# A change to a kernel

A Trainium2 kernel in raw Bass. Each change is traced through the code before it is run; then its result is given, and at the end why.

## The inputs

From the reference program:

~~~python
kernel_name = 'mk_flamingo_gated_d2_seqx_r8_b98d10'
~~~

The reference program's inputs, by name, type and shape:

~~~text
x: float32 [32, 128, 128]
ctx_1024: float32 [32, 128, 128]
g_xattn: float32 [2]
g_ffn: float32 [2]
L0_xattn_Wq: float32 [128, 128]
L0_xattn_bq: float32 [128]
L0_xattn_Wk: float32 [128, 128]
L0_xattn_bk: float32 [128]
L0_xattn_Wv: float32 [128, 128]
L0_xattn_bv: float32 [128]
L0_xattn_Wo: float32 [128, 128]
L0_xattn_bo: float32 [128]
L0_ffn_ln_scale: float32 [128]
L0_ffn_ln_bias: float32 [128]
L0_ffn_attn_w: float32 [128, 128]
L0_ffn_attn_b: float32 [128]
L0_ffn_gate_w: float32 [8, 128]
L0_ffn_w1: float32 [8, 128, 512]
L0_ffn_b1: float32 [8, 512]
L0_ffn_w2: float32 [8, 512, 128]
L0_ffn_b2: float32 [8, 128]
L0_ffn_next_w: float32 [128, 128]
L0_ffn_next_b: float32 [128]
L1_xattn_Wq: float32 [128, 1024]
L1_xattn_Wk: float32 [128, 1024]
L1_xattn_Wv: float32 [128, 1024]
L1_xattn_Wo: float32 [1024, 128]
L1_xattn_bo: float32 [128]
L1_ffn_router_w: float32 [8, 128]
L1_ffn_gate_w: float32 [8, 352, 128]
L1_ffn_up_w: float32 [8, 352, 128]
L1_ffn_down_w: float32 [8, 128, 352]
~~~

## The kernel

This version passes the check below. Parts that the changes do not touch are left out, as marked.

~~~python
from contextlib import ExitStack
import numpy as np
import concourse.bass as bass
from concourse import mybir
ALU = mybir.AluOpType
ACT = mybir.ActivationFunctionType
F32 = mybir.dt.float32
F16 = mybir.dt.float16
BF16 = mybir.dt.bfloat16
I32 = mybir.dt.int32
AX = mybir.AxisListType
P = 128
B = 32
PAIRS = B // 2
# ... lines 15 to 18 left out
E = 8
H0 = 4
# ... lines 21 to 34 left out
def both_products(nc, out, pairs, start=True, stop=True):
    last = None
    for n, (lhsT, rhs) in enumerate(pairs):
        last = nc.tensor.matmul(out, lhsT, rhs, start=start and n == 0, stop=stop and n == len(pairs) - 1,
                                skip_group_check=True)
    return last
class Setup:
    pass
def prepare(nc, ctx, normed, raw, A, k):
    def sb(name, shape, dt=F32):
        return ctx.enter_context(nc.sbuf_tensor(name, shape, dt))
    k.x_sb = sb("x_sb", [P, B + AHEAD, ROW])
    k.ctx_sb = sb("ctx_sb", [P, B + 3, P])
    k.cT = sb("cT", [P, 2, B + 2, P], F16)
    k.cT_hi, k.cT_lo = k.cT[:, 0], k.cT[:, 1]
    k.ident = sb("ident", [P, P])
# ... lines 51 to 53 left out
    k.stack_sel = sb("stack_sel", [P, 4, H, 4, D0], F16)
    k.w0T_hi = sb("w0T_hi", [P, 3, P], F16)
    k.w0T_lo = sb("w0T_lo", [P, 3, P], F16)
# ... lines 57 to 60 left out
    k.attn_wT = sb("attn_wT", [P, P])
    k.next_wT = sb("next_wT", [P, P])
    k.ffn_cols = sb("ffn_cols", [P, 4])
    k.b1 = sb("b1", [P, E, H0])
    k.b2 = sb("b2", [P, E])
    k.w1 = sb("w1", [P, E, H0 * P])
    k.w2 = sb("w2", [P, E, H0, P])
    k.M = sb("M", [P, 2, H, P], F16)
    k.M_hi, k.M_lo = k.M[:, 0], k.M[:, 1]
    k.w_hi = sb("w_hi", [P, SPLIT], F16)
    k.w_lo = sb("w_lo", [P, SPLIT], F16)
# ... lines 72 to 83 left out
    k.ffn0_landed = ctx.enter_context(nc.semaphore("ffn0_landed"))
    k.norms = Norms(nc, normed, k)
    k.pick_strip = k.norms.shared[:, 1, 1].rearrange("p u n -> p (u n)").bitcast(BF16).rearrange("p (j n) -> p j n", j=4)
# ... lines 87 to 89 left out
    k.norms.xn = k.w_raw[:, 0:8 * P].rearrange("p (w s u n) -> p w s u n", w=2, s=2, u=2)
# ... lines 91 to 99 left out
    with ExitStack() as tmp:
        def tb(name, shape, dt=F32):
            return tmp.enter_context(nc.sbuf_tensor(name, shape, dt))
        def sem(name):
            return tmp.enter_context(nc.semaphore(name))
# ... lines 105 to 110 left out
        names = "small_landed g_landed tg_ready zeroed const_ready moved_ready split_hi numbered centred".split()
        small_landed, g_landed, tg_ready, zeroed, const_ready, moved_ready, split_hi, numbered, centred = map(sem, names)
        with nc.Block() as block:
# ... lines 114 to 131 left out
            def _(pool):
                nc.gpsimd.memset(k.ident[:, :], 0.0).then_inc(const_ready, 1)
                nc.gpsimd.iota(numbers[:, :], pattern=[[P, B]], base=0, channel_multiplier=1).then_inc(numbered, 1)
                pool.wait_ge(const_ready, 1)
                nc.gpsimd.affine_select(out=k.ident[:, :], in_=k.ident[:, :], compare_op=ALU.not_equal, fill=1.0,
# ... lines 137 to 159 left out
            def _(pe):
                pe.wait_ge(const_ready, 2)
                pe.wait_ge(small_landed, 16 * 7)
                for n in range(6):
                    nc.tensor.transpose(banks[n][:, 0:P], small[:, n, :], k.ident[:, :]).then_inc(moved_ready, 1)
                pe.wait_ge(centred, 3)
                nc.tensor.transpose(banks[6][:, 0:E], router_c[:, :], k.ident[0:E, 0:E]).then_inc(moved_ready, 1)
            @block.vector
            def _(dve):
# ... lines 169 to 184 left out
                nc.vector.tensor_scalar(router_c[:, :], router[:, :], router_bn[:, 6:7], None, ALU.subtract).then_inc(centred, 1)
# ... lines 186 to 188 left out
                for n in range(3):
                    dve.wait_ge(split_hi, n + 1)
                    nc.vector.tensor_tensor(k.w0T_lo[:, n, :], banks[n][:, 0:P], k.w0T_hi[:, n, :], ALU.subtract).then_inc(split_hi, 1)
# ... lines 192 to 194 left out
                nc.vector.tensor_copy(k.attn_wT[:, :], banks[4][:, 0:P]).then_inc(split_hi, 1)
                nc.vector.tensor_copy(k.next_wT[:, :], banks[5][:, 0:P]).then_inc(split_hi, 1)
# ... lines 197 to 213 left out
def load_weights(nc, sp, A, k):
# ... lines 215 to 221 left out
    for n, name in enumerate(("L0_ffn_ln_scale", "L0_ffn_ln_bias", "L0_ffn_attn_b", "L0_ffn_next_b")):
        sp.dma_start(k.ffn_cols[:, n:n + 1], column(A[name])).then_inc(k.ffn0_landed, 16)
        ffn0 += 16
    sp.dma_start(k.w1[:, :, :], A["L0_ffn_w1"].rearrange("e d h -> d e h")).then_inc(k.ffn0_landed, 16)
    sp.dma_start(k.w2[:, :, :, :].rearrange("p e c n -> p (e c) n"),
                 A["L0_ffn_w2"].rearrange("e (c p) n -> p (e c) n", p=P)).then_inc(k.ffn0_landed, 16)
    with nc.allow_non_contiguous_dma(reason="small bias columns"):
        sp.dma_start(k.b1[:, :, :].rearrange("p e c -> p (e c)"),
                     A["L0_ffn_b1"].rearrange("e (c p) -> p (e c)", p=P)).then_inc(k.ffn0_landed, 16)
        sp.dma_start(k.b2[:, :], A["L0_ffn_b2"].rearrange("e p -> p e")).then_inc(k.ffn0_landed, 16)
# ... lines 232 to 238 left out
def load_rows(nc, sp, k, i, landed, before=None):
# ... lines 240 to 247 left out
class Norms:
    def __init__(self, nc, ctx, k):
        def sb(name, shape):
            return ctx.enter_context(nc.sbuf_tensor("n_" + name, shape, F32))
        def sem(name):
            return ctx.enter_context(nc.semaphore("n_" + name))
# ... lines 254 to 261 left out
        self.primed, self.bn_done, self.stats_ready, self.var_ready, self.rstd_ready, self.ready = map(
            sem, "primed bn_done stats_ready var_ready rstd_ready ready".split())
# ... lines 264 to 269 left out
    def statistics(self, dve, g, w, wait=True):
# ... lines 271 to 281 left out
    def deviations(self, pool, g, w, wait=True):
        pool.wait_ge(self.var_ready, 2 * g + 2)
        if wait:
            pool.wait_ge(self.ready, 4 * (g - 1))
        self.nc.gpsimd.tensor_tensor(self.rstd[:, w, :, :], self.var[:, w, :, :], self.half[:, :, :], ALU.pow).then_inc(self.rstd_ready, 1)
    def normalised(self, dve, g, w):
        dve.wait_ge(self.rstd_ready, g + 1)
        for s in range(2):
            for u in range(2):
                self.nc.vector.tensor_scalar(self.xn[:, w, s, u, :], self.x(2 * g + u), self.stats[:, w, u, 0:1], self.rstd[:, w, s, u:u + 1],
                                             ALU.subtract, ALU.mult).then_inc(self.ready, 1)
def normalise(nc, pool, stats, x_b, out, work, s, count):
    nc.gpsimd.tensor_tensor(work[:, 0:1], stats[:, 1:2], work[:, 3:4], ALU.add).then_inc(s, 1)
    nc.gpsimd.tensor_tensor(out, x_b, stats[:, 0:1].broadcast_to([P, P]), ALU.subtract).then_inc(s, 1)
# ... lines 296 to 299 left out
def first_attention(nc, A, k):
# ... lines 301 to 304 left out
    with ExitStack() as ctx:
        def sb(name, shape, dt=F32):
            return ctx.enter_context(nc.sbuf_tensor("l0_" + name, shape, dt))
        def sem(name):
            return ctx.enter_context(nc.semaphore("l0_" + name))
# ... lines 310 to 314 left out
        xn = k.norms.shared[:, 0]
        bias_row = sb("bias_row", [P, P])
        T_hi = sb("T_hi", [P, P], F16)
        T_lo = sb("T_lo", [P, P], F16)
        qk_hi = sb("qk_hi", [P, 2, 2, P], F16)
        qk_lo = sb("qk_lo", [P, 2, 2, P], F16)
        stack = sb("stack", [P, DEEP, 2, 4, P], F16)
        V = sb("V", [P, 2, H, G])
        neg_max = k.norms.shared[:, 1, 0]
# ... lines 324 to 328 left out
        heads_out, headsT = (k.norms.shared[:, 0, w, 1, :] for w in range(2))
# ... lines 330 to 332 left out
        names = ("primed bn_done stats_ready norm_step xn_ready cT_hi_ready cT_ready bias_added T_moved T_hi_ready T_lo_ready qk_done qk_hi_ready "
                 "qk_lo_ready v_done V_ready q_stacked k_stacked stack_q stack_k scored max_ready maxT_moved maxT_ready shifted "
                 "exp_done pv_done sums_ready sums_moved inv_ready heads_ready heads_moved headsT_ready projected x_done tokens_landed w_hi_ready").split()
        (primed, bn_done, stats_ready, norm_step, xn_ready, cT_hi_ready, cT_ready, bias_added, T_moved, T_hi_ready, T_lo_ready, qk_done, qk_hi_ready,
         qk_lo_ready, v_done, V_ready, q_stacked, k_stacked, stack_q, stack_k, scored, max_ready, maxT_moved, maxT_ready, shifted,
         exp_done, pv_done, sums_ready, sums_moved, inv_ready, heads_ready, heads_moved, headsT_ready, projected, x_done, tokens_landed, w_hi_ready) = map(sem, names)
        def row(t, n):
            return t[:, bass.ds(n, 1), 0:P].rearrange("p a n -> p (a n)")
        def every_step(engine, step):
            for n in range(FIRST, DEEP * LOOP[0]):
                step(n, n, lambda ahead, n=n: 0 <= n + ahead < B)
            with engine.Fori(*LOOP) as i:
# ... lines 345 to 350 left out
        def folded_lo(dve, n):
            dve.wait_ge(k.M_hi_ready, n + 1)
            nc.vector.scalar_tensor_tensor(out=k.M_lo[:, there(n), :], in0=k.fold_bank[n][:, :].rearrange("p (h n) -> p h n", h=4), scalar=k.tg[:, 1:2],
                                           in1=k.M_hi[:, there(n), :], op0=ALU.mult, op1=ALU.subtract).then_inc(k.M_lo_ready, 1)
        k.folded_lo = folded_lo
        with nc.Block() as block:
            @block.sync
            def _(sp):
                for n in range(1, LOADS):
                    load_tokens(sp, A, k, n, tokens_landed)
                k.ffn0_total = load_weights(nc, sp, A, k)
# ... lines 362 to 365 left out
            def _(dve):
# ... lines 367 to 383 left out
                def transposed_lo(n):
                    dve.wait_ge(T_hi_ready, n + 1)
                    nc.vector.tensor_tensor(T_lo[:, :], front_bank[:, 0:P], T_hi[:, :], ALU.subtract).then_inc(T_lo_ready, 1)
                def projected_lo(n, s):
                    dve.wait_ge(qk_hi_ready, 2 * n + 2)
                    for m in range(2):
                        nc.vector.scalar_tensor_tensor(out=qk_lo[:, s % 2, m, :], in0=front_bank[:, (2 + m) * P:(3 + m) * P],
                                                       scalar=k.bias0[:, m:m + 1], in1=qk_hi[:, s % 2, m, :],
                                                       op0=ALU.add, op1=ALU.subtract).then_inc(qk_lo_ready, 1)
# ... lines 393 to 416 left out
                def add_to_x(n):
                    dve.wait_ge(projected, n + 1)
                    dve.wait_ge(bias_added, n + 1)
                    nc.vector.tensor_tensor(row(k.x_sb, n), misc_bank[:, 2 * P:3 * P], row(k.x_sb, n), ALU.add).then_inc(x_done, 1)
                def step(n, s, live):
                    if live(3):
                        transposed_lo(n + 3)
                    if live(-3):
                        add_to_x(n - 3)
# ... lines 426 to 445 left out
                    if isinstance(n, int):
                        if n == 0:
                            k.norms.prime()
                        if n in (B - 4, B - 3):
                            dve.wait_ge(k.norms.primed, 2)
                            k.norms.statistics(dve, n - B + 4, n - B + 4, wait=False)
                        if n in (B - 2, B - 1):
                            k.norms.normalised(dve, n - B + 2, n - B + 2)
                        if n in (B - 1, B):
                            k.norms.statistics(dve, n - B + 3, (n - B + 3) % 2)
# ... lines 456 to 459 left out
            def _(pool):
                pool.wait_ge(primed, 7)
                def step(n, s, live):
# ... lines 463 to 466 left out
                    if s + 5 >= 2:
                        pool.wait_ge(T_moved, b - 1)
# ... lines 469 to 471 left out
                    nc.gpsimd.tensor_tensor(row(k.cT_lo, b), row(k.ctx_sb, b), row(k.cT_hi, b), ALU.subtract).then_inc(cT_ready, 1)
# ... lines 473 to 475 left out
                def split(c):
                    some = bass.ds(c * SPLIT_STEP, SPLIT_STEP)
                    nc.gpsimd.tensor_copy(k.w_hi[:, some], k.w_raw[:, some]).then_inc(w_hi_ready, 1)
                    pool.wait_ge(w_hi_ready, c + 1)
                    nc.gpsimd.tensor_tensor(k.w_lo[:, some], k.w_raw[:, some], k.w_hi[:, some], ALU.subtract)
# ... lines 481 to 483 left out
                with pool.Fori(SPLIT_FROM // DEEP, SPLIT_TO // DEEP) as i:
                    for s in range(DEEP):
                        step(DEEP * i + s, DEEP + s, lambda ahead: True)
                        split(DEEP * i + s - SPLIT_FROM)
                pool.wait_ge(k.norms.primed, 2)
                for g in range(4):
                    k.norms.deviations(pool, g, g % 2, wait=g > 1)
            @block.scalar
            def _(act):
# ... lines 493 to 495 left out
                def transposed_hi(n):
                    act.wait_ge(T_moved, n + 1)
                    nc.scalar.activation(T_hi[:, :], front_bank[:, 0:P], ACT.Copy).then_inc(T_hi_ready, 1)
                def projected_hi(n, s):
                    act.wait_ge(qk_done, n + 1)
                    for m in range(2):
                        nc.scalar.activation(qk_hi[:, s % 2, m, :], front_bank[:, (2 + m) * P:(3 + m) * P], ACT.Identity,
                                             bias=k.bias0[:, m:m + 1]).then_inc(qk_hi_ready, 1)
                def stacked(n, s, m, done, ready):
                    act.wait_ge(done, n + 1)
                    nc.scalar.activation(stack[:, s % DEEP, m].rearrange("p j n -> p (j n)"), stack_bank[:, :], ACT.Copy).then_inc(ready, 1)
# ... lines 507 to 509 left out
                def sums_out(n):
                    act.wait_ge(pv_done, n + 1)
                    nc.scalar.activation(sums[:, :], sum_bank[:, :], ACT.Copy).then_inc(sums_ready, 1)
# ... lines 513 to 530 left out
                for n in range(4):
                    act.wait_ge(k.folded, n // 2 + 1)
                    nc.scalar.activation(k.M_hi[:, there(n), :], k.fold_bank[n][:, :].rearrange("p (h n) -> p h n", h=4), ACT.Identity, scale=k.tg[:, 1:2])\
                        .then_inc(k.M_hi_ready, 1)
            @block.tensor
            def _(pe):
                def transpose(n, s):
                    pe.wait_ge(xn_ready, n + 1)
                    if s >= 1:
                        pe.wait_ge(qk_lo_ready, 2 * n)
                    if s >= 4:
                        pe.wait_ge(V_ready, n - 3)
                    nc.tensor.transpose(front_bank[:, 0:P], xn[:, s % 2, 0, :], k.ident[:, :]).then_inc(T_moved, 1)
                def project(n, beside):
# ... lines 545 to 547 left out
                    for m, (hi, lo) in enumerate(((T_hi[:, :], T_lo[:, :]), (row(k.cT_hi, n), row(k.cT_lo, n)))):
                        last = both_products(nc, front_bank[:, (2 + m) * P:(3 + m) * P],
                                             [(v[:, m, :], t) for v, t in ((k.w0T_hi, hi), (k.w0T_lo, hi), (k.w0T_hi, lo))])
                    last.then_inc(qk_done, 1)
                def project_values(n, s, beside):
# ... lines 553 to 557 left out
                    last = both_products(nc, front_bank[:, P:2 * P], [(row(t, n), v[:, 2, :]) for v, t in
                                                                      ((k.w0T_hi, k.cT_hi), (k.w0T_lo, k.cT_hi), (k.w0T_hi, k.cT_lo))])
                    last.then_inc(v_done, 1)
                def stack_up(n, s, m, done):
# ... lines 562 to 565 left out
                    for j in range(4):
                        sel = [k.stack_sel[:, 2 * m + part, 4 * j:4 * j + 4].rearrange("p h c d -> p (h c d)") for part in range(2)]
                        last = both_products(nc, stack_bank[:, j * P:j * P + P], [(sel[0], qk_hi[:, s % 2, m, :]), (sel[1], qk_lo[:, s % 2, m, :])])
                    last.then_inc(done, 1)
                def score_by_query(n, s, unit):
                    if unit == 0:
                        pe.wait_ge(stack_k, n + 1)
                    if s >= 1 or unit:
                        pe.wait_ge(max_ready, R * n + 2 * unit)
                    for j in range(4):
                        for r in (2 * unit, 2 * unit + 1):
# ... lines 577 to 580 left out
                def transpose_maxima(n, s, beside):
                    if not beside:
                        pe.wait_ge(max_ready, R * n + R)
                    if s >= 3:
                        pe.wait_ge(x_done, n - 2)
                    nc.tensor.transpose(misc_bank[:, 0:P], neg_max[:, s % 2, :], k.ident[:, :]).then_inc(maxT_moved, 1)
                def score_by_key(n, s, unit):
                    if unit == 0:
                        pe.wait_ge(maxT_ready, n + 1)
                    pe.wait_ge(exp_done, R * n + R + 2 * unit)
                    for j in range(4):
                        for r in (2 * unit, 2 * unit + 1):
# ... lines 593 to 595 left out
                    for j in range(4):
                        for r in (2 * unit, 2 * unit + 1):
# ... lines 598 to 610 left out
                def transpose_sums(n):
                    pe.wait_ge(sums_ready, n + 1)
                    for j in range(4):
                        last = nc.tensor.transpose(sum_bank[:, j * P:j * P + P], sums[:, j * P:j * P + P], k.ident[:, :])
                    last.then_inc(sums_moved, 1)
                def transpose_heads(n, s, beside):
                    pe.wait_ge(heads_ready, n + 1)
                    if not beside and s >= 1:
                        pe.wait_ge(x_done, n)
                    nc.tensor.transpose(misc_bank[:, P:2 * P], heads_out[:, :], k.ident[:, :]).then_inc(heads_moved, 1)
                def project_heads(n):
                    pe.wait_ge(headsT_ready, n + 1)
                    nc.tensor.matmul(misc_bank[:, 2 * P:3 * P], headsT[:, :], k.wo0[:, :], start=True, stop=True).then_inc(projected, 1)
                def fold(u):
                    for t in range(4):
                        for half in range(2):
                            some = slice(HD1 * half, HD1 * half + HD1)
                            last = nc.tensor.matmul(k.fold_bank[2 * u + half][:, t * P:t * P + P], k.wvT[some, 4 * u + t, :], k.wo1[some, 4 * u + t, :],
                                                    start=True, stop=True, tile_position=(HD1 * half, 0))
                    last.then_inc(k.folded, 1)
                def step(n, s, live):
                    if live(1):
                        score_by_query(n + 1, s + 1, 0)
                    if live(-1):
                        score_by_key(n - 1, s - 1, 1)
                    if live(0):
                        transpose_maxima(n, s, live(1))
                    if live(-2):
                        transpose_sums(n - 2)
                    if isinstance(n, int) and n == B:
                        pe.wait_ge(k.late_landed, 16 * 2)
                        fold(0)
                    if isinstance(n, int) and n == B + 1:
                        fold(1)
                    if live(0):
                        project_values(n, s, live(3))
                    if live(2):
                        stack_up(n + 2, s + 2, 0, q_stacked)
                    if live(3):
                        project(n + 3, live(0))
                    if live(1):
                        score_by_query(n + 1, s + 1, 1)
                    if live(0):
                        score_by_key(n, s, 0)
                    if live(2):
                        stack_up(n + 2, s + 2, 1, k_stacked)
                    if live(-2):
                        transpose_heads(n - 2, s - 2, live(0))
                    if live(-1):
                        weigh(n - 1, s - 1, live(0))
                    if live(4):
                        transpose(n + 4, s + 4)
                    if live(-2):
                        project_heads(n - 2)
                for n in range(WARM_UP):
                    nc.tensor.matmul(sum_bank[:, :], k.pick_half[:, 0, :], k.pick_half[:, 0:4, :].rearrange("p h n -> p (h n)"),
                                     start=True, stop=True)
                every_step(pe, step)
def first_ffn(nc, A, k, norms):
    with ExitStack() as ctx:
        def sb(name, shape, dt=F32):
            return ctx.enter_context(nc.sbuf_tensor("f0_" + name, shape, dt))
        def sem(name):
            return ctx.enter_context(nc.semaphore("f0_" + name))
# ... lines 675 to 688 stand in the diff
            def _(sp):
                for c, (c0, rows) in enumerate(CHUNKS):
                    sp.dma_start(k.downT[0:rows, c, :, :].rearrange("p e n -> p (e n)"), A["L1_ffn_down_w"][c0:c0 + rows, :]).then_inc(k.down_landed, 16)
# ... lines 692 to 698 stand in the diff
                    nc.vector.tensor_copy(znT[:, w, 0, :], t_bank[:, 0:2 * P]).then_inc(T_ready, 1)
                    nc.vector.tensor_scalar(znT[:, w, 1, :], t_bank[:, 2 * P:4 * P], k.ffn_cols[:, 0:1], k.ffn_cols[:, 1:2],
                                            ALU.mult, ALU.add).then_inc(T_ready, 1)
# ... lines 702 to 707 stand in the diff
                    dve.wait_ge(back_done, g + 1)
                    for u in range(2):
                        nc.vector.scalar_tensor_tensor(out=norms.x(2 * g + u), in0=attn_bank[:, (2 + u) * P:(3 + u) * P], scalar=k.tg[:, 2:3],
                                                       in1=norms.x(2 * g + u), op0=ALU.mult, op1=ALU.add).then_inc(x_done, 1)
                k.folded_lo(dve, 2)
                transposed(0, 0)
                k.folded_lo(dve, 3)
# ... lines 715 to 733 stand in the diff
                nc.scalar.activation(unit[:, 1:2], unit[:, 0:1], ACT.Gelu)
                act.wait_ge(k.ffn0_landed, k.ffn0_total)
                def hidden(g, e):
                    for c in range(H0):
# ... lines 738 to 752 stand in the diff
                def transpose(g, w):
                    pe.wait_ge(norms.ready, 4 * g + 4)
                    for s in range(2):
# ... lines 756 to 791 stand in the diff
        def sb(name, shape, dt=F32):
            return ctx.enter_context(nc.sbuf_tensor("l1_" + name, shape, dt))
        def sem(name):
            return ctx.enter_context(nc.semaphore("l1_" + name))
        carrier = sb("carrier", [P, 3])
        taker = sb("taker", [P, 8])
        bn = sb("bn", [P, 2, 6])
        stats = sb("stats", [P, 2, 2])
        work = sb("work", [P, 2, 4])
        xn = sb("xn", [P, 2, P])
        bias_row = sb("bias_row", [P, P])
        T_hi = sb("T_hi", [P, P], F16)
        T_lo = sb("T_lo", [P, P], F16)
        qk_hi = sb("qk_hi", [P, 2, 2, H // 2, P], F16)
        qk_lo = sb("qk_lo", [P, 2, 2, H // 2, P], F16)
        qk = k.w1[:, 0:4, :].rearrange("p (u m) n -> p u m n", u=2)
        Z = sb("Z", [P, 2, H, P + 1])
        neg_max = sb("neg_max", [P, P])
        neg_maxT = sb("neg_maxT", [P, P], BF16)
        probs = sb("probs", [P, H, P])
        inv = sb("inv", [P, H])
        acc = sb("acc", [P, 2, ROW])
        rows = sb("rows", [P, 2, ROW])
        rowsT = sb("rowsT", [P, 2, P])
        logits = sb("logits", [P, 2, E])
        best = sb("best", [P, 2])
        equal = sb("equal", [P, 2, E])
        less8 = sb("less8", [P, E])
        first = sb("first", [P, 2])
        onehot = sb("onehot", [P, 2, E], BF16)
        before = sb("before", [P, P], BF16)
        ones = sb("ones", [P, P], BF16)
        ranks = sb("ranks", [P, 3, E])
        place = sb("place", [P, 2, E])
        slot = sb("slot", [P, 2])
        slot_i = sb("slot_i", [P, 2], mybir.dt.uint32)
        region = sb("region", [P, E])
        ends = sb("ends", [P, E])
        tiles_i = sb("tiles_i", [1, E], I32)
        tiles = sb("tiles", [1, E])
        upto = sb("upto", [1, 2, 4 + E])
        skip = sb("skip", [1, E])
        tile_no_i = sb("tile_no_i", [1, LISTED, E], I32)
        tile_no = sb("tile_no", [1, LISTED, E])
        passed = sb("passed", [1, LISTED, E])
        skipped = sb("skipped", [1, LISTED, E])
        owner = sb("owner", [1, LISTED])
        offset = sb("offset", [1, LISTED])
        digit = sb("digit", [1, TILES_STEP])
        digits = sb("digits", [1, LISTED // TILES_STEP, TILES_STEP])
        code = sb("code", [1, LISTED // TILES_STEP])
        tz_bank, qk_bank = (ctx.enter_context(nc.psum_tensor(f"l1_{name}", [P, 512], F32)) for name in ("tz", "qk_bank"))
        a_bank, b_bank, pv_bank = (
            [ctx.enter_context(nc.psum_tensor(f"l1_{name}{n}", [P, 512], F32)) for n in range(2)]
            for name in ("a", "b", "pv"))
        names = ("primed bn_done stats_ready norm_step xn_ready bias_added T_moved T_hi_ready T_lo_ready qk_done qk_ready qk_hi_ready qk_lo_ready "
                 "z_done Z_ready scored max_ready maxT_moved maxT_ready shifted exp_done pv_done inv_ready "
                 "summed x_done consts ones_ready rowsT_moved rowsT_ready routed chosen chose ranked placing slots_ready scattered "
                 "tiling ends_ready").split()
        (primed, bn_done, stats_ready, norm_step, xn_ready, bias_added, T_moved, T_hi_ready, T_lo_ready, qk_done, qk_ready, qk_hi_ready, qk_lo_ready,
         z_done, Z_ready, scored, max_ready, maxT_moved, maxT_ready, shifted, exp_done, pv_done, inv_ready,
         summed, x_done, consts, ones_ready, rowsT_moved, rowsT_ready, routed, chosen, chose, ranked, placing, slots_ready, scattered,
# ... lines 854 to 858 left out
        with nc.Block() as block:
# ... lines 860 to 867 left out
            def _(dve):
# ... lines 869 to 884 left out
                nc.vector.memset(acc[:, :, :], 0.0).then_inc(x_done, 2)
                def transposed_lo(n):
                    dve.wait_ge(T_hi_ready, n + 1)
                    nc.vector.tensor_tensor(T_lo[:, :], tz_bank[:, 0:P], T_hi[:, :], ALU.subtract).then_inc(T_lo_ready, 1)
# ... lines 889 to 897 left out
                def sums(n, w, m):
# ... lines 899 to 904 left out
                    for h, total in enumerate((row(k.x_sb, n), acc[:, w, 0:P])):
                        j = 2 * m + h
                        if m == 0 and h == 1:
                            dve.wait_ge(x_done, n + 1)
# ... lines 909 to 962 left out
                dve.wait_ge(x_done, 2)
# ... lines 964 to 1023 left out
                with dve.Fori(1, PAIRS) as i:
# ... lines 1025 to 1029 left out
                j = PAIRS - 1
# ... lines 1031 to 1045 left out
                dve.wait_ge(placing, 5 * PAIRS)
                then(nc.vector.scalar_tensor_tensor(out=tiles_i[:, :], in0=ends[0:1, :], scalar=float(P - 1), in1=region[0:1, :],
                                                    op0=ALU.add, op1=ALU.subtract))
# ... lines 1049 to 1073 left out
            def _(pool):
# ... lines 1075 to 1081 left out
                def bias(n, column):
# ... lines 1083 to 1089 left out
                def rows_out(n, u, j=None):
# ... lines 1091 to 1093 left out
                    nc.gpsimd.tensor_tensor(rows[:, u, :].rearrange("p (a n) -> p a n", a=1), k.x_sb[:, bass.ds(n, 1), :],
                                            acc[:, u, :].rearrange("p (a n) -> p a n", a=1), ALU.add).then_inc(x_done, 1)
                def rests(n, w):
                    for u in range(2):
                        for m in range(2):
                            pool.wait_ge(qk_hi_ready, 4 * n + 2 * u + m + 1)
                            nc.gpsimd.tensor_tensor(qk_lo[:, w, m, Q * u:Q * u + Q].rearrange("p t n -> p (t n)"), qk[:, u, m, :],
                                                    qk_hi[:, w, m, Q * u:Q * u + Q].rearrange("p t n -> p (t n)"), ALU.subtract).then_inc(qk_lo_ready, 1)
                def pair(i, j=None):
                    for u in range(2):
                        n = 2 * i + u
                        pool.wait_ge(T_moved, n + 1)
                        normal(n + 2, u)
                        bias(n + 2, 4 + u)
# ... lines 1108 to 1121 left out
                for u in range(2):
                    bias(u, 4 + u)
# ... lines 1124 to 1126 left out
                with pool.Fori(1, PAIRS) as i:
                    pair(i, i - 1)
                scatter(PAIRS - 1)
                pool.wait_ge(scattered, 16 * B)
            @block.scalar
            def _(act):
                act.wait_ge(primed, 6)
                nc.scalar.activation(carrier[:, 2:3], carrier[:, 0:1], ACT.Exp).then_inc(exp_done, 4)
                def transposed_hi(n):
                    act.wait_ge(T_moved, n + 1)
                    nc.scalar.activation(T_hi[:, :], tz_bank[:, 0:P], ACT.Copy).then_inc(T_hi_ready, 1)
                def projected(n, m, u):
                    act.wait_ge(qk_done, 4 * n + 2 * u + m + 1)
                    act.wait_ge(qk_lo_ready, 4 * n + 2 * u + m + 1)
                    nc.scalar.activation(qk[:, u, m, :], qk_bank[:, :], ACT.Copy).then_inc(qk_ready, 1)
                def projected_hi(n, w, m, u):
                    act.wait_ge(qk_ready, 4 * n + 2 * u + m + 1)
                    nc.scalar.activation(qk_hi[:, w, m, Q * u:Q * u + Q].rearrange("p t n -> p (t n)"), qk[:, u, m, :], ACT.Copy)\
# ... lines 1145 to 1150 left out
                def z_out(n, w, q):
                    act.wait_ge(z_done, Q * n + q + 1)
                    nc.scalar.activation(Z[:, w, Q * q:Q * q + Q, 0:P], tz_bank[:, :].rearrange("p (h n) -> p h n", h=Q), ACT.Copy)\
# ... lines 1154 to 1163 left out
                with act.Fori(0, PAIRS) as i:
# ... lines 1165 to 1189 left out
            def _(pe):
                pe.wait_ge(primed, 6)
                def transpose(n, w, wait=True):
                    pe.wait_ge(xn_ready, n + 1)
                    if wait:
                        pe.wait_ge(Z_ready, Q * n - Q + 2)
                    nc.tensor.transpose(tz_bank[:, 0:P], xn[:, w, :], k.ident[:, :]).then_inc(T_moved, 1)
                def project(n, m, u, wait=True):
# ... lines 1198 to 1201 left out
                    hi, lo = ((row(k.cT_hi, n), row(k.cT_lo, n)) if m else (T_hi[:, :], T_lo[:, :]))
                    for t in range(Q):
                        w_hi, w_lo = (v[:, m, Q * u + t, :] for v in (k.wqk_hi, k.wqk_lo))
                        last = both_products(nc, qk_bank[:, t * P:t * P + P], [(w_hi, hi), (w_lo, hi), (w_hi, lo)])
                    last.then_inc(qk_done, 1)
                def project_context(n, w, q):
# ... lines 1208 to 1211 left out
                    last = both_products(nc, tz_bank[:, :],
# ... lines 1213 to 1227 left out
                def transpose_maxima(n):
                    pe.wait_ge(max_ready, 4 * n + 4)
                    nc.tensor.transpose(a_bank[0][:, 0:P], neg_max[:, :], k.ident[:, :]).then_inc(maxT_moved, 1)
# ... lines 1231 to 1245 left out
                def route_transpose(j, v):
                    pe.wait_ge(x_done, 2 * j + v + 3)
                    nc.tensor.transpose(pv_bank[1 - v][:, SIDE:SIDE + P], rows[:, v, 0:P], k.ident[:, :]).then_inc(rowsT_moved, 1)
# ... lines 1249 to 1253 left out
                def route_ranks(j):
                    pe.wait_ge(chose, 2 * j + 2)
                    for v, parts in enumerate(([(before, 0)], [(before, 1), (ones, 0)], [(ones, 0), (ones, 1)])):
                        last = both_products(nc, pv_bank[1][:, SIDE + v * E:SIDE + v * E + E], [(t[:, :], onehot[:, u, :]) for t, u in parts])
# ... lines 1258 to 1274 left out
                for u in range(2):
                    for m in range(2):
# ... lines 1277 to 1281 left out
                        last = both_products(nc, tz_bank[:, :],
# ... lines 1283 to 1319 left out
                with pe.Fori(1, PAIRS) as i:
# ... lines 1321 to 1326 left out
                pe.wait_ge(x_done, B + 2)
                for v in range(2):
                    route_transpose(PAIRS - 1, v)
                keep_awake(nc, k, b_bank[0], 2)
                route_logits(PAIRS - 1)
                keep_awake(nc, k, b_bank[0], 5)
                route_ranks(PAIRS - 1)
                keep_awake(nc, k, b_bank[0], 4)
                pe.wait_ge(slots_ready, PAIRS)
# ... lines 1336 to 1339 left out
def second_ffn(nc, k, out):
# ... lines 1341 to 1344 left out
    with ExitStack() as ctx:
        def sb(name, shape, dt=F32):
            return ctx.enter_context(nc.sbuf_tensor("f1_" + name, shape, dt))
        def sem(name):
            return ctx.enter_context(nc.semaphore("f1_" + name))
# ... lines 1350 to 1360 left out
        T_hi = sb("T_hi", [P, 2, U * P], F16)
        T_lo = sb("T_lo", [P, 2, U * P], F16)
        silu = sb("silu", [P, 2, I1])
        hid = sb("hid", [P, 2, I1])
        hidT = sb("hidT", [P, 2, WIDE])
        result = sb("result", [P, 2, U, P])
# ... lines 1367 to 1371 left out
        names = ("primed zeroed taker_ready bn_done stats_ready var_ready rstd_done rstd_ready hn_ready T_moved T_hi_ready T_lo_ready gate_done up_done "
                 "silu_ready hid_ready hidT_moved hidT_ready down_done token_ready result_ready stored_even stored_odd").split()
        (primed, zeroed, taker_ready, bn_done, stats_ready, var_ready, rstd_done, rstd_ready, hn_ready, T_moved, T_hi_ready, T_lo_ready, gate_done, up_done,
         silu_ready, hid_ready, hidT_moved, hidT_ready, down_done, token_ready, result_ready, stored_even, stored_odd) = map(sem, names)
# ... lines 1376 to 1380 left out
        def every_step(engine, step):
            for i in range(3):
                step(i, i // 2, i % 2, lambda ahead, i=i: 0 <= i + ahead < STEPS)
            with engine.Fori(1, LOOP) as m:
# ... lines 1385 to 1388 left out
        with nc.Block() as block:
            @block.sync
            def _(sp):
                load_rows(nc, sp, k, 2, k.rows_landed[0])
                load_rows(nc, sp, k, 3, k.rows_landed[1])
                with sp.Fori(2, STEPS // 2) as m:
# ... lines 1395 to 1398 left out
            def _(dve):
# ... lines 1400 to 1429 left out
                def transposed_lo(i, p):
                    dve.wait_ge(T_hi_ready, U * i + U)
                    nc.vector.tensor_tensor(T_lo[:, p, :], t_bank[:, 0:U * P], T_hi[:, p, :], ALU.subtract).then_inc(T_lo_ready, U)
                def first_lo(v):
                    dve.wait_ge(T_hi_ready, v + 1)
                    nc.vector.tensor_tensor(T_lo[:, 0, tile(v)], first_bank[v][:, 0:P], T_hi[:, 0, tile(v)], ALU.subtract).then_inc(T_lo_ready, 1)
                def hidden(i, v, w):
                    dve.wait_ge(up_done, U * i + v + 1)
                    dve.wait_ge(silu_ready, U * i + v + 1)
                    nc.vector.tensor_tensor(hid[:, w, :], up_bank[w][:, 0:I1], silu[:, w, :], ALU.mult).then_inc(hid_ready, 1)
                def results(i, v, half_i, p):
# ... lines 1441 to 1445 left out
                    nc.vector.scalar_tensor_tensor(out=result[:, p, v, :], in0=out_bank[:, 0:P], scalar=k.tg[:, 3:4],
                                                   in1=row(U * i + v), op0=ALU.mult, op1=ALU.add).then_inc(result_ready, 1)
                def step(i, half_i, p, live):
                    begins = isinstance(i, int) and i == 0
                    for v in range(U):
                        if live(0):
                            hidden(i, v, (p + v) % 2)
# ... lines 1453 to 1475 left out
            def _(pool):
# ... lines 1477 to 1491 left out
                def scatter(i, p):
# ... lines 1493 to 1496 left out
                    for v in range(U):
                        nc.gpsimd.indirect_dma_start(out, bass.IndirectOffsetOnAxis(token[:, p, v:v + 1], 0), result[:, p, v, :], None,
# ... lines 1499 to 1511 left out
            def _(act):
                act.wait_ge(primed, 2)
                nc.scalar.activation(carrier[:, 2:3], carrier[:, 0:1], ACT.Silu)
                def normalised(i, v, p):
                    act.wait_ge(rstd_ready, U * i + v + 1)
                    nc.scalar.activation(hn[:, v, :], row(U * i + v), ACT.Identity, bias=shift[:, p, v:v + 1],
                                         scale=rstd[:, p, v:v + 1]).then_inc(hn_ready, 1)
                def transposed_hi(i, p):
                    act.wait_ge(T_moved, U * i + U)
                    nc.scalar.activation(T_hi[:, p, :], t_bank[:, 0:U * P], ACT.Copy).then_inc(T_hi_ready, U)
                def first_hi(v):
                    act.wait_ge(T_moved, v + 1)
                    nc.scalar.activation(T_hi[:, 0, tile(v)], first_bank[v][:, 0:P], ACT.Copy).then_inc(T_hi_ready, 1)
# ... lines 1525 to 1527 left out
                def hidden_transposed(n, w):
                    act.wait_ge(hidT_moved, n + 1)
                    nc.scalar.activation(hidT[:, w, :], hT_bank[w][:, 0:WIDE], ACT.Copy).then_inc(hidT_ready, 1)
# ... lines 1531 to 1552 left out
            def _(pe):
# ... lines 1554 to 1557 left out
                def transpose(i):
                    pe.wait_ge(hn_ready, U * i + U)
                    for v in range(U):
                        last = nc.tensor.transpose(t_bank[:, v * P:v * P + P], hn[:, v, :], k.ident[:, :])
                    last.then_inc(T_moved, U)
                def first_transpose(v):
                    pe.wait_ge(hn_ready, v + 1)
                    nc.tensor.transpose(first_bank[v][:, 0:P], hn[:, v, :], k.ident[:, :]).then_inc(T_moved, 1)
                def first_products(i, v, p, e, need):
# ... lines 1567 to 1570 left out
                    for hi, lo, bank, done in ((k.gate_hi, k.gate_lo, gate_bank, gate_done), (k.up_hi, k.up_lo, up_bank, up_done)):
                        weights = [t[:, bass.ds(e, 1), :].rearrange("p a n -> p (a n)") for t in (hi, lo)]
                        both_products(nc, bank[w][:, 0:I1], [(T[0], weights[0]), (T[0], weights[1]), (T[1], weights[0])]).then_inc(done, 1)
                def transpose_hidden(n, w):
                    pe.wait_ge(hid_ready, n + 1)
                    for c, (c0, height) in enumerate(CHUNKS):
                        last = nc.tensor.transpose(hT_bank[w][0:height, c * P:c * P + P], hid[:, w, c0:c0 + height], k.ident[:, :])
# ... lines 1578 to 1613 left out
def build(nc, A, out):
    with ExitStack() as ctx:
        k = Setup()
        with ExitStack() as normed:
            with ExitStack() as raw, ExitStack() as banks:
# ... lines 1619 to 1621 left out
                first_ffn(nc, A, k, k.norms)
# ... lines 1623 to 1647 left out
~~~

## The check

Each version is built for the chip and then run in the instruction-level simulator with its race detector on. The run must end, and the outputs must be finite and agree with the reference within bounds. A version can fail by a data race, a semaphore race, a deadlock, NaN or inf, wrong values, a read of memory that it has not written, or a refusal by the build. The simulator fills memory that was never written with NaN and refuses most reads of bytes that still belong to an earlier tile.

## Change 1, to the kernel above

~~~diff
--- before.py
+++ after.py
@@ -675,14 +675,18 @@
         unit = sb("unit", [P, 3])
         znT = sb("znT", [P, 2, 2, 2 * P])
         xaT = sb("xaT", [P, 2 * P])
+        xa_hi = sb("xa_hi", [P, 2 * P], F16)
+        xa_lo = sb("xa_lo", [P, 2 * P], F16)
+        w1_hi = sb("w1_hi", [P, 2, H0 * P], F16)
+        w1_lo = sb("w1_lo", [P, 2, H0 * P], F16)
         hid = sb("hid", [P, H0, 2 * P])
         eoT = sb("eoT", [P, 2 * P])
         outT = sb("outT", [P, 2 * P])
         t_bank, attn_bank, eo_bank, next_bank = (ctx.enter_context(nc.psum_tensor(f"f0_bank{n}", [P, 512], F32)) for n in range(4))
         hid_bank = k.fold_bank
-        names = ("primed T_moved T_ready attn_done xa_ready "
+        names = ("primed T_moved T_ready attn_done xa_ready xa_hi_ready xa_lo_ready w1_hi_ready w1_lo_ready "
                  "hid_done hid_ready eo_done eo_ready next_done outT_ready back_done x_done").split()
-        (primed, T_moved, T_ready, attn_done, xa_ready,
+        (primed, T_moved, T_ready, attn_done, xa_ready, xa_hi_ready, xa_lo_ready, w1_hi_ready, w1_lo_ready,
          hid_done, hid_ready, eo_done, eo_ready, next_done, outT_ready, back_done, x_done) = map(sem, names)
         with nc.Block() as block:
             @block.sync
@@ -692,7 +696,6 @@
             @block.vector
             def _(dve):
                 nc.vector.memset(unit[:, 0:1], 0.0).then_inc(primed, 1)
-                nc.vector.memset(unit[:, 2:3], 0.0).then_inc(x_done, 2)
                 dve.wait_ge(k.ffn0_landed, k.ffn0_total)
                 def transposed(g, w):
                     dve.wait_ge(T_moved, g + 1)
@@ -702,6 +705,8 @@
                 def attended(g, w):
                     dve.wait_ge(T_ready, 2 * g + 1)
                     dve.wait_ge(attn_done, g + 1)
+                    if g:
+                        dve.wait_ge(xa_lo_ready, g)
                     nc.vector.scalar_tensor_tensor(out=xaT[:, :], in0=attn_bank[:, 0:2 * P], scalar=k.ffn_cols[:, 2:3],
                                                    in1=znT[:, w, 0, :], op0=ALU.add, op1=ALU.add).then_inc(xa_ready, 1)
                 def add_to_x(g):
@@ -715,19 +720,43 @@
                 attended(0, 0)
                 transposed(1, 1)
                 norms.normalised(dve, 2, 0)
-                with dve.Fori(0, 2) as m:
-                    for e in range(E):
-                        g, w = m * E + e, 1 - e % 2
+                for g in range(PAIRS):
+                    w = 1 - g % 2
+                    if g + 1 < PAIRS:
                         attended(g + 1, w)
+                    if g + 2 < PAIRS:
                         transposed(g + 2, 1 - w)
+                    if g + 3 < PAIRS:
                         norms.normalised(dve, g + 3, w)
+                    if g:
+                        add_to_x(g - 1)
+                    if g + 4 < PAIRS:
                         norms.statistics(dve, g + 4, 1 - w)
-                        add_to_x(g)
+                add_to_x(PAIRS - 1)
             @block.gpsimd
             def _(pool):
-                with pool.Fori(0, 2) as m:
-                    for e in range(E):
-                        norms.deviations(pool, m * E + e + 4, e % 2)
+                pool.wait_ge(k.ffn0_landed, k.ffn0_total)
+                def split(g):
+                    if g >= 2:
+                        pool.wait_ge(hid_done, H0 * (g - 1))
+                    nc.gpsimd.tensor_copy(w1_hi[:, g % 2, :], k.w1[:, g % E, :]).then_inc(w1_hi_ready, 1)
+                    pool.wait_ge(w1_hi_ready, g + 1)
+                    nc.gpsimd.tensor_tensor(w1_lo[:, g % 2, :], k.w1[:, g % E, :], w1_hi[:, g % 2, :], ALU.subtract).then_inc(w1_lo_ready, 1)
+                def attended_lo(g):
+                    pool.wait_ge(xa_hi_ready, g + 1)
+                    if g:
+                        pool.wait_ge(hid_done, H0 * g)
+                    nc.gpsimd.tensor_tensor(xa_lo[:, :], xaT[:, :], xa_hi[:, :], ALU.subtract).then_inc(xa_lo_ready, 1)
+                split(0)
+                attended_lo(0)
+                split(1)
+                for g in range(PAIRS):
+                    if g and g + 3 < PAIRS:
+                        norms.deviations(pool, g + 3, 1 - g % 2)
+                    if g + 1 < PAIRS:
+                        attended_lo(g + 1)
+                    if g + 2 < PAIRS:
+                        split(g + 2)
             @block.scalar
             def _(act):
                 act.wait_ge(primed, 1)
@@ -738,15 +767,28 @@
                         act.wait_ge(hid_done, H0 * g + c + 1)
                         nc.scalar.activation(hid[:, c, :], hid_bank[c][:, 0:2 * P], ACT.Gelu, bias=k.b1[:, e, c:c + 1])\
                             .then_inc(hid_ready, 1)
+                def attended_hi(g):
+                    act.wait_ge(xa_ready, g + 1)
+                    if g:
+                        act.wait_ge(hid_done, H0 * g)
+                    nc.scalar.activation(xa_hi[:, :], xaT[:, :], ACT.Copy).then_inc(xa_hi_ready, 1)
+                def result(g):
+                    act.wait_ge(next_done, g + 1)
+                    if g:
+                        act.wait_ge(back_done, g)
+                    nc.scalar.activation(outT[:, :], next_bank[:, 0:2 * P], ACT.Gelu, bias=k.ffn_cols[:, 3:4]).then_inc(outT_ready, 1)
+                attended_hi(0)
                 hidden(0, 0)
-                with act.Fori(0, 2) as m:
-                    for e in range(E):
-                        g = m * E + e
-                        act.wait_ge(eo_done, g + 1)
-                        nc.scalar.activation(eoT[:, :], eo_bank[:, 0:2 * P], ACT.Identity, bias=k.b2[:, e:e + 1]).then_inc(eo_ready, 1)
-                        act.wait_ge(next_done, g + 1)
-                        nc.scalar.activation(outT[:, :], next_bank[:, 0:2 * P], ACT.Gelu, bias=k.ffn_cols[:, 3:4]).then_inc(outT_ready, 1)
-                        hidden(g + 1, (e + 1) % E)
+                for g in range(PAIRS):
+                    if g:
+                        result(g - 1)
+                    if g + 1 < PAIRS:
+                        attended_hi(g + 1)
+                    act.wait_ge(eo_done, g + 1)
+                    nc.scalar.activation(eoT[:, :], eo_bank[:, 0:2 * P], ACT.Identity, bias=k.b2[:, g % E:g % E + 1]).then_inc(eo_ready, 1)
+                    if g + 1 < PAIRS:
+                        hidden(g + 1, (g + 1) % E)
+                result(PAIRS - 1)
             @block.tensor
             def _(pe):
                 pe.wait_ge(k.ffn0_landed, k.ffn0_total)
@@ -756,36 +798,44 @@
                         for u in range(2):
                             last = nc.tensor.transpose(t_bank[:, (2 * s + u) * P:(2 * s + u + 1) * P], norms.xn[:, w, s, u, :], k.ident[:, :])
                     last.then_inc(T_moved, 1)
-                def attend(g, w, back=True):
+                def attend(g, w):
                     pe.wait_ge(T_ready, 2 * g + 2)
-                    if back:
-                        pe.wait_ge(x_done, 2 * g)
+                    if g > 2:
+                        pe.wait_ge(x_done, 2 * (g - 2))
                     nc.tensor.matmul(attn_bank[:, 0:2 * P], k.attn_wT[:, :], znT[:, w, 1, :], start=True, stop=True).then_inc(attn_done, 1)
-                def first_product(g, e):
-                    pe.wait_ge(xa_ready, g + 1)
+                def first_product(g):
+                    pe.wait_ge(w1_lo_ready, g + 1)
+                    pe.wait_ge(xa_lo_ready, g + 1)
                     for c in range(H0):
-                        nc.tensor.matmul(hid_bank[c][:, 0:2 * P], k.w1[:, e, c * P:c * P + P], xaT[:, :],
-                                         start=True, stop=True).then_inc(hid_done, 1)
+                        hi, lo = (t[:, g % 2, c * P:c * P + P] for t in (w1_hi, w1_lo))
+                        both_products(nc, hid_bank[c][:, 0:2 * P], [(hi, xa_hi[:, :]), (lo, xa_hi[:, :]), (hi, xa_lo[:, :])]).then_inc(hid_done, 1)
+                def back(g):
+                    pe.wait_ge(outT_ready, g + 1)
+                    pe.wait_ge(xa_ready, min(g + 3, PAIRS))
+                    for u in range(2):
+                        last = nc.tensor.transpose(attn_bank[:, (2 + u) * P:(3 + u) * P], outT[:, u * P:u * P + P], k.ident[:, :])
+                    last.then_inc(back_done, 1)
                 transpose(0, 0)
-                attend(0, 0, back=False)
+                attend(0, 0)
                 transpose(1, 1)
-                first_product(0, 0)
-                with pe.Fori(0, 2) as m:
-                    for e in range(E):
-                        g = m * E + e
-                        for c in range(H0):
-                            pe.wait_ge(hid_ready, H0 * g + c + 1)
-                            last = nc.tensor.matmul(eo_bank[:, 0:2 * P], k.w2[:, e, c, :], hid[:, c, :], start=c == 0, stop=c == H0 - 1)
-                        last.then_inc(eo_done, 1)
-                        attend(g + 1, 1 - e % 2)
-                        transpose(g + 2, e % 2)
-                        pe.wait_ge(eo_ready, g + 1)
-                        nc.tensor.matmul(next_bank[:, 0:2 * P], k.next_wT[:, :], eoT[:, :], start=True, stop=True).then_inc(next_done, 1)
-                        first_product(g + 1, (e + 1) % E)
-                        pe.wait_ge(outT_ready, g + 1)
-                        for u in range(2):
-                            last = nc.tensor.transpose(attn_bank[:, (2 + u) * P:(3 + u) * P], outT[:, u * P:u * P + P], k.ident[:, :])
-                        last.then_inc(back_done, 1)
+                first_product(0)
+                for g in range(PAIRS):
+                    e = g % E
+                    if g + 1 < PAIRS:
+                        attend(g + 1, 1 - g % 2)
+                    if g + 2 < PAIRS:
+                        transpose(g + 2, g % 2)
+                    for c in range(H0):
+                        pe.wait_ge(hid_ready, H0 * g + c + 1)
+                        last = nc.tensor.matmul(eo_bank[:, 0:2 * P], k.w2[:, e, c, :], hid[:, c, :], start=c == 0, stop=c == H0 - 1)
+                    last.then_inc(eo_done, 1)
+                    if g:
+                        back(g - 1)
+                    if g + 1 < PAIRS:
+                        first_product(g + 1)
+                    pe.wait_ge(eo_ready, g + 1)
+                    nc.tensor.matmul(next_bank[:, 0:2 * P], k.next_wT[:, :], eoT[:, :], start=True, stop=True).then_inc(next_done, 1)
+                back(PAIRS - 1)
 def second_attention(nc, k):
     Q = 4
     with ExitStack() as ctx:
~~~

### Trace

1. Hunks in order.
 - Declarations: adds `xa_hi`, `xa_lo`, `w1_hi`, `w1_lo` in F16 and four semaphores.
 - Vector: drops the memset that gave `x_done` a head start of 2. `attended` gains a wait on `xa_lo_ready`. The loop is unrolled over 16 pairs without the overrun, and `add_to_x` is one trip later.
 - Pool: adds `split` and `attended_lo`; `deviations` moves to g+3.
 - Scalar: adds `attended_hi` and `result`; the result is one trip later.
 - PE: `attend` has a looser `x_done` wait, `first_product` uses three F16 products, and the `back` transposes run one trip later. Banks: `attn_bank`, `hid_bank`, `eo_bank`, `next_bank`, `t_bank`.

2. Space and operand legality. Added per partition: 512 + 512 + 2048 + 2048 = 5120 bytes. The allocator total cannot be formed because many declarations are left out. The pool operands `w1_hi`, `k.w1`, `xaT`, `xa_hi` are all in SBUF, so the PSUM ban on GpSimd (the Trainium skill, PSUM page) is not touched. Each product writes 256 fp32 columns, within a bank. Each chunk's group starts with `start` in its own bank.

3. Are the new F16 tiles written before they are read? `first_product(0)` waits `w1_lo_ready >= 1` and `xa_lo_ready >= 1`. `split(0)` writes hi, waits `w1_hi_ready >= 1`, then writes lo. `attended_lo(0)` waits `xa_hi_ready >= 1`, from `attended_hi(0)`, which waits `xa_ready >= 1`. Pool first waits for `k.ffn0_landed`, so `k.w1` is there. Closed.

4. Are they overwritten too early? `split(2)` reuses slot 0 and waits `hid_done >= 4`, all chunks of `first_product(0)`. In trip 7, `split(9)` waits 32, the chunks through pair 7, whose slot is 1: right. `attended_lo(8)` and `attended_hi(8)` both wait 32. `first_product(7)` itself waited for `xa_lo_ready >= 8`, so pool's read of `xa_hi` for pair 7 has ended too. `attended(8)` waits `xa_lo_ready >= 8` before rewriting `xaT`; that follows the scalar read through `xa_hi_ready`. Closed.

5. Does the norm pipeline keep its indices? Statistics and deviations 0 to 3 come from the attention phase. Pool trips 1 to 12 give deviations 4 to 15, with `1 - g % 2` equal to (g+3)%2. Vector trips 0 to 11 give statistics 4 to 15. Normalised is 2 before the loop and 3 to 15 in trips 0 to 12. In trip 1, `normalised(4)` needs `rstd_ready >= 5`; `deviations(4)` needs `var_ready >= 10`, from `statistics(4)` in trip 0. The body of `statistics` is left out, but its calls keep their order after the normalisation. `normalised(g+3)` rewrites `xn` of pair g+1, whose transpose was awaited by `transposed(g+1)` already. Closed on the printed lines.

6. Can the engines block one another? Take trip 1. PE `attend(2)` needs `T_ready >= 6`, given by `transposed(2)` in vector trip 0, which needs PE's `transpose(2)` in trip 0. The second product needs `hid_ready`, from `hidden(1)` at the end of scalar trip 0. `back(0)` needs `outT_ready >= 1`, from `result(0)` at the start of scalar trip 1, which needs `next_done >= 1` from PE trip 0. It also needs `xa_ready >= 3`, from `attended(2)`, after `attend(2)` and `xa_lo_ready >= 2`. `first_product(2)` needs `attended_lo(2)`, fed by `attended_hi(2)`, which precedes scalar's `eo_done` wait. No cycle. In trip 15 `first_product` is skipped, `result(14)` and `back(14)` run, then `next` and `back(15)`. No cycle there either.

7. The smaller banks and tiles. `eo_bank`: the product of pair g follows `eo_ready >= g`, awaited before `next` in the previous trip. `next_bank`: `back(g-1)` waits `outT_ready >= g` before `next` for g. `eoT` is rewritten after `result(g-1)` has waited `next_done >= g`. `outT` is rewritten after `back_done >= g`. `hid_bank[c]` is rewritten after `hid_ready`; `fold_bank` 2 and 3 are read by `folded_lo` before `attended(0)`, which `first_product(0)` follows. `t_bank`: `attend(g+1)` waited both increments of `transposed(g+1)`. Closed.

8. `attn_bank`, left half. `attend(g+1)` follows `first_product(g)`, which implies `attended(g)`. For the bank collision with `add_to_x`, `attend(3)` waits `x_done >= 2`, so `add_to_x(0)` is done; `attend(8)` waits 12, covering pairs 0 to 5, and `back(6)` is issued only after it. With the head start removed, the counts are exact: 2 per pair. Closed.

9. `attn_bank`, right half. `back(p)` rewrites columns 2P to 4P, which vector reads in `add_to_x(p-1)`. What orders that read before the write? Middle trip, p=6 in trip 7: `attend(8)` waited `x_done >= 12`, which covers `add_to_x(5)`. `back(6)` also waits `xa_ready >= 9`, from `attended(8)`, later in vector's order than `add_to_x(5)`. Ordered.

10. The tail: p=14 in trip 15. `if g + 1 < PAIRS` skips `attend(16)`. The last one, `attend(15)`, waited `x_done >= 26`, pairs 0 to 12 only. `pe.wait_ge(xa_ready, min(g + 3, PAIRS))` is `min(17, 16)` = 16, given by `attended(15)`. In vector trip 14 that stands before `add_to_x(13)`. So the wait reaches only `add_to_x(12)`. Is another path from `add_to_x(13)` to PE available? After it vector only runs `add_to_x(14)` and `add_to_x(15)`, which signal `x_done` alone, and only `attend` waits on `x_done`. The other wait, `outT_ready >= 15`, comes from `result(14)`, which waits `back_done >= 14`: that is the producer of the data `add_to_x(13)` reads, not its reader. Nothing orders the read before the write.

11. p=15 has the same gap: `back(15)` waits `outT_ready >= 16` and `xa_ready >= 16`, while `add_to_x(14)` raises `x_done` to 30 and no one waits for 30. The PSUM page of the Trainium skill says a TensorE write and a VectorE read in one bank and quadrant collide; here both touch the same columns of `attn_bank`. In usual timing the read finishes well before, so values would probably be right; the order is still missing.

12. Weighing: steps 3 to 8 close and the split products preserve the values. The removed overrun took with it the `attend` wait that protected the last two `back` transposes. The lack of ordering in steps 10 and 11 exists on every schedule. The forecast is a data race on `attn_bank` between `add_to_x(13)` and `back(14)`. The remaining doubt is whether the detector flags an unordered pair whose simulated times lie apart, with the unseen space total behind it.

Verdict before the run: it fails with a data race (chance of passing: 21 in 100).

### Result

The version failed with a data race.

~~~text
PsumBankConflict: PSUM bank conflict (core 0): PE WRITE(f0_bank1) and the earlier DVE READ(f0_bank1) both use PSUM bank 5, partitions 0-31, and nothing orders them: the earlier instruction is DVE instruction #803 and engine PE is only synchronized with DVE instructions through #801.
Prior Instruction I-3468 : DVE TensorScalarPtr out=[dt.float32@x_sb_set+3564:[[5280, 128], [1, 128]]] in=[dt.float32@f0_bank1_set+384:[[512, 128], [1, 128]], dt.float32@tg_set+2:[[4, 128], [1, 1]], dt.float32@x_sb_set+3564:[[5280, 128], [1, 128]]] op0=AluOpType.mult reverse0=False op1=AluOpType.add reverse1=False apply_transpose=False is_tensor_scalar_addr=False is_scalar_tensor_tensor=True is_tensor_tensor_scan=False negate_second_output=False  update:S[f0_x_done]++1
Current Instruction I-4450 :  PE Matmult wait:S[f0_xa_ready]>=16 out=[dt.float32@f0_bank1_set+256:[[512, 128], [1, 128]]] in=[dt.float32@ident_set:[[128, 128], [1, 128]], dt.float32@f0_outT_set:[[256, 128], [1, 128]]] start_tensor_calc=True stop_tensor_calc=True is_transpose=True tile_size=(128, 128) tile_position=(0, 0) 
~~~

## Trying a fix

Step 10 found it. `f0_bank1` is `attn_bank`; DVE #803 is `add_to_x(13)` for `u` = 1 (x row 27), the PE transpose is `back(14)`, and #801 is `attended(15)`. A wait for `2 * g` in `back` also cures the pair in step 11.

~~~diff
--- before.py
+++ after.py
@@ -813,4 +813,6 @@
                     pe.wait_ge(outT_ready, g + 1)
                     pe.wait_ge(xa_ready, min(g + 3, PAIRS))
+                    if g:
+                        pe.wait_ge(x_done, 2 * g)
                     for u in range(2):
                         last = nc.tensor.transpose(attn_bank[:, (2 + u) * P:(3 + u) * P], outT[:, u * P:u * P + P], k.ident[:, :])
~~~

`back(14)` now waits for 28 and `back(15)` for 30, the ends of `add_to_x(13)` and `add_to_x(14)`. No cycle arises: `add_to_x(g - 1)` needs only `back(g - 1)`, issued earlier. The next increments need `back_done` from this very call, so the count cannot race. Earlier calls already had this order through `xa_ready`. The remaining risk is a fault in later stages that the stop hid, such as a dependence on the removed overrun. Chance of passing: 88 in 100.

The patched version passed the check.

The pass bears out that the order which step 10 found missing was the fault. It does not show whether the accesses overlap in time on a chip. The patch cures the fault; for pairs 1 to 13 it repeats existing order. It gives up no part of the change. In the forecast, "needs only `back(g - 1)`" is false: vector must first pass its earlier calls, such as `attended(g + 1)` for `g` up to 14. The wait on `xa_ready` in `back(g)` already reached those calls, except `add_to_x(13)` for `back(15)`, which the new wait for 28 in `back(14)` covers, so there is still no cycle. The cause's "x row 27" rests on the left-out `ROW`.

## Why change 1 failed

The deciding rule is in the Trainium skill's PSUM page: accesses of different engines to one bank and quadrant need a semaphore between them. Before the change, `attend(15)` and `attend(16)`, each issued ahead of the `back` transposes of its trip, supplied it for the last two pairs. So did `first_product(15)` and `first_product(16)`, also issued ahead of them: their waits on `xa_ready` for 16 and 17 reached `attended(15)` and `attended(16)`, which then followed `add_to_x(13)` and `add_to_x(14)` in vector's order. A chip does not arbitrate, so an overlap would raise an error and could give wrong data; whether these accesses overlap in time was not measured.

The trace in hindsight. Step 10 decided it, with the right cause and the right pair. Step 12 is false in "the `attend` wait that protected the last two `back` transposes" as the work of the removed overrun. In the kernel above the overrun call `attend(16)` protected only `back(15)`: its `x_done` wait of 32, less the head start of 2, covers pairs 0 to 14. `back(14)` was protected by `attend(15)`: 30 less 2, pairs 0 to 13. The change lost that order because `attend(15)` now waits for only 26 and because `add_to_x(13)` now follows `attended(15)`, so that a wait on `xa_ready` no longer covers it.

The result settles the doubt whether the detector flags the unordered pair, and shows that the build found space. The second gap, in step 11, is closed in the patched version by the wait for 30. Step 5 rested partly on the left-out body of `statistics`; the pass shows no fault there.

To carry over. When a consumer is delayed by a trip and overrun trips are cut from a pipelined loop, recount for the last trips which wait orders each access before the next conflicting access by another engine, to the same bytes or to the same PSUM bank and quadrant, especially where a target is clamped by `min` or its carrier is skipped.
